# A change to a kernel

A Trainium2 kernel in raw Bass. Each change is traced through the code before it is run; then its result is given, and at the end why.

## The inputs

From the reference program:

~~~python
kernel_name = 'mk_xattn_ffn_d2_seqx_r4_53aaa3'
~~~

The reference program's inputs, by name, type and shape:

~~~text
x: float32 [4, 512, 256]
ctx_1024: float32 [4, 64, 256]
mask_1x1xSxS2_ik1: int32 [1, 1, 512, 64]
L0_xattn_tab_g: float32 [256]
L0_xattn_tab_b: float32 [256]
L0_xattn_vid_g: float32 [256]
L0_xattn_vid_b: float32 [256]
L0_xattn_Wq: float32 [256, 768]
L0_xattn_Wk: float32 [256, 768]
L0_xattn_Wv: float32 [256, 768]
L0_xattn_q_g: float32 [768]
L0_xattn_q_b: float32 [768]
L0_xattn_k_g: float32 [768]
L0_xattn_k_b: float32 [768]
L0_xattn_Wo: float32 [768, 256]
L0_xattn_bo: float32 [256]
L0_ffn_w1_w: float32 [1024, 256]
L0_ffn_w1_s: float32 [1024]
L0_ffn_w2_w: float32 [1024, 256]
L0_ffn_w2_s: float32 [1024]
L0_ffn_h1_w: float32 [1024, 1024]
L0_ffn_h1_s: float32 [1024]
L0_ffn_h2_w: float32 [1024, 1024]
L0_ffn_h2_s: float32 [1024]
L0_ffn_w3_w: float32 [256, 1024]
L0_ffn_w3_s: float32 [256]
L1_xattn_Wq: float32 [256, 256]
L1_xattn_bq: float32 [256]
L1_xattn_Wk: float32 [256, 256]
L1_xattn_bk: float32 [256]
L1_xattn_Wv: float32 [256, 256]
L1_xattn_bv: float32 [256]
L1_xattn_Wo: float32 [256, 256]
L1_xattn_bo: float32 [256]
L1_ffn_gate_w: float32 [256, 8]
L1_ffn_gate_b: float32 [8]
L1_ffn_w1: float32 [8, 256, 1024]
L1_ffn_b1: float32 [8, 1024]
L1_ffn_w2: float32 [8, 1024, 256]
L1_ffn_b2: float32 [8, 256]
~~~

## The kernel

This version passes the check below. Parts that the changes do not touch are left out, as marked.

~~~python
from contextlib import ExitStack
import numpy as np
import concourse.bass as bass
from concourse import mybir
F32 = mybir.dt.float32
F32R = mybir.dt.float32r
BF16 = mybir.dt.bfloat16
I32 = mybir.dt.int32
U32 = mybir.dt.uint32
ALU = mybir.AluOpType
ACT = mybir.ActivationFunctionType
AX = mybir.AxisListType
P = 128
B, S, D = 4, 512, 256
KEYS = 64
ROWS = B * KEYS
TT = S // P
# ... lines 18 to 24 left out
H1, DH1 = 16, 16
G1 = P // DH1
NG1 = H1 // G1
PAIRS1 = H1 // 2
# ... lines 29 to 56 left out
def after(eng, sem, turn, per_turn, n):
    eng.wait_ge(sem, turn * per_turn + (n + 1))
class Order:
# ... lines 60 to 64 left out
    def join(self):
        if self.turn is None:
            self.eng.wait_ge(self.sem, self.n)
        else:
            after(self.eng, self.sem, self.turn, self.per_turn, self.n)
    def step(self, ins):
        self.mark(ins)
        self.join()
    def end(self):
        assert self.n == self.per_turn, (self.n, self.per_turn)
def build(nc, x, ctxt, mask, cols_d, rows_d, const_d, wk0_d, wv0_d, wq0_d, wo0_d, wk1_d, wv1_d, wq1_d, wo1_d,
          fw1_d, fw2_d, fh1_d, fh2_d, fw3_d, gate_w_d, ew1_d, ew2_d, eb2_d, rows_d2, ffn_copy, out):
    top = ExitStack()
    with top:
        base = -(-nc.sbuf_base // 128) * 128
        def at(name, shape, kb, dt=F32):
            return nc.alloc_sbuf_tensor_at(name, shape, dt, offset=base + int(kb * 1024))
# ... lines 82 to 100 left out
        head_sum = at("head_sum", [P, TT, H1], 26.5)
# ... lines 102 to 137 left out
        mask_i = at("mask_i", [P, TT, KEYS], 173.5, I32)
        keep_f = at("keep_f", [P, TT, 2, KEYS], 174.5)
        qb_wide = at("qb_wide", [P, PAIRS, P], 177.5)
        w_mean = at("w_mean", [P, D], 180.5)
        f_ha = [at("f_ha_" + n, [P, KH, S], kb, F32R) for n, kb in (("hi", 125.5), ("lo", 141.5))]
        f_hb = [at("f_hb_" + n, [P, KH, S], kb, F32R) for n, kb in (("hi", 157.5), ("lo", 173.5))]
        f_xT = [at("f_xT_" + n, [P, KD, S], kb, F32R) for n, kb in (("hi", 157.5), ("lo", 161.5))]
# ... lines 145 to 151 stand in the diff
        c_oT = at("c_oT", [P, NG1, S], 150.5)
        k1_blocks = at("k1_blocks", [P, 2, NG1, HALF1, KEYS], 185.5)
        v1_blocks = at("v1_blocks", [P, 2, PAIRS1, 2 * DH1], 154.5)
        shift_in = at("shift_in", [P, NT], 203.625)
        shift_out = at("shift_out", [P, NT], 203.6875)
        ew2 = at("ew2", [P, E, KH, D], 37.5)
# ... lines 158 to 200 left out
        ps = top.enter_context(nc.psum_tensor("ps", [P, 8, 512], F32))
        def con(name, n):
            return const[:, CONST_AT[name]:CONST_AT[name] + n]
# ... lines 204 to 207 left out
        ident = con("ident", P)
# ... lines 209 to 220 left out
        f_tp_full, f_x_hi, f_x_lo, f_mm_full, f_act_out, f_up_taken, f_split, f_y_taken, f_var, f_norm, f_dve = (
# ... lines 222 to 243 left out
        def bit_steps(order, c, weights):
# ... lines 245 to 260 left out
            nc.vector.tensor_reduce(weight_bits_f[:, c:c + 1], bits[:, 0:n], AX.X, ALU.max).then_inc(f_bits_or, 1)
# ... lines 262 to 266 left out
        def take_bits(dve, c, bank):
            dve.wait_ge(f_bits_sum, c + 1)
            nc.vector.tensor_copy(inexact[:, c:c + 1], ps[:, bank, 0:1]).then_inc(f_checked, 1)
        def normalise(pool, dst, batch, done, done_turn, per_turn, first, src=x_res):
# ... lines 271 to 277 left out
            pool.tensor_tensor(dst, dst, wide(rstd_all[:, bass.ts(batch, TT)]), ALU.mult).then_inc(done, 1)
# ... lines 279 to 290 left out
        LAST = B - 1
        UNIT_BANKS = (1, 6, 7)
# ... lines 293 to 296 left out
        ACT_UNITS = VT_UNITS + B * VW_UNITS + 1
# ... lines 298 to 324 left out
        def attn0_gpsimd(pool):
# ... lines 326 to 334 left out
            def query_rstd(b):
# ... lines 336 to 338 left out
                pool.tensor_tensor(q_rstd[:], q_var[:], con("minus_half", TT), ALU.pow).then_inc(a_q_rstd, 1)
# ... lines 340 to 346 left out
            def divide(b, j):
                pool.wait_ge(a_inv, TT * b + j + 1)
                p = a_tok[:, b % 2, j, :].rearrange("p (n k) -> p n k", k=KEYS)
                pool.tensor_tensor(p, p, head_sum[:, j, 0:H0].unsqueeze(2).broadcast_to([P, H0, KEYS]), ALU.mult)\
                    .then_inc(a_prob, 1)
# ... lines 352 to 358 left out
            pool.sem_inc(f_y_taken, TT - 1)
# ... lines 360 to 392 left out
        def attn0_tensor(pe):
            def columns(b):
# ... lines 395 to 415 left out
            def scores(b, j):
                n = b * TT + j
                if n >= 2:
                    pe.wait_ge(a_s_taken, n - 1)
                for h in range(2):
                    for k in range(KD):
                        ins = nc.tensor.matmul(ps[:, 2 + 2 * (j % 2) + h, 0:HALF], a_xT[:, k, j * P:(j + 1) * P],
                                               m_all[:, b, k, h * HALF:(h + 1) * HALF],
                                               start=(k == 0), stop=(k == KD - 1))
                ins.then_inc(a_s_full, 1)
            def probabilities(b, first):
                if first == 0:
                    pe.wait_ge(a_prob, TT * (b + 1))
                    if b < LAST:
                        pe.wait_ge(a_q_var, b + 2)
                for g in range(first, first + 2):
                    if g >= 2 or b == LAST:
                        pe.wait_ge(a_pT_out, b * PAIRS + g - 1)
                    for j in range(TT):
                        ins = nc.tensor.transpose(ps[:, g % 2, j * P:(j + 1) * P],
                                                  a_tok[:, b % 2, j, g * P:(g + 1) * P], ident)
                    ins.then_inc(a_pT_full, 1)
# ... lines 438 to 454 left out
            def value_columns(u):
                bank = unit_bank(u)
# ... lines 457 to 464 left out
            def value_outputs(b, i):
                u = VT_UNITS + b * VW_UNITS + i
                bank = unit_bank(u)
# ... lines 468 to 565 left out
            bank = unit_bank(u)
# ... lines 567 to 572 left out
            for i in range(2):
                bank = unit_bank(u + 1 + i)
# ... lines 575 to 580 left out
            bank = unit_bank(u + 3)
# ... lines 582 to 613 left out
        def attn0_scalar(act):
# ... lines 615 to 622 left out
            def columns(b):
# ... lines 624 to 629 left out
            def exponential(b, j):
                act.wait_ge(a_sub, TT * b + j + 1)
                nc.scalar.activation(a_tok[:, b % 2, j, :], a_tok[:, b % 2, j, :], ACT.Exp).then_inc(a_exp, 1)
            def probabilities(b, first):
                for g in range(first, first + 2):
                    act.wait_ge(a_pT_full, PAIRS * b + g + 1)
                    if g == 0 and b:
                        act.wait_ge(a_o_full, TT * b)
                    nc.scalar.activation(a_pT[:, g, :], ps[:, g % 2, :], ACT.Identity).then_inc(a_pT_out, 1)
# ... lines 639 to 661 left out
            nc.scalar.activation(gram[:].rearrange("p k n -> p (k n)"), ps[:, 3, :], ACT.Identity).then_inc(p_g_out, 1)
# ... lines 663 to 669 left out
            for g in range(PAIRS):
                act.wait_ge(p_m_full, g + 1)
                nc.scalar.activation(m_all[:, :, :, 2 * g * KEYS:(2 * g + 1) * KEYS],
                                     ps[:, M_BANKS[g % 2][0], :].rearrange("p (c b k) -> p b c k", c=KD, b=B),
                                     ACT.Identity).then_inc(p_even, 1)
# ... lines 675 to 712 left out
        def attn0_vector(dve):
            order = Order(dve, p_dve)
            def x_stats(b):
# ... lines 716 to 722 left out
                nc.vector.tensor_scalar(var_eps[:, batch(b)], mean_var[:, batch(b), 1], 1.0 + EPS, EPS * EPS,
                                        ALU.mult, ALU.add).then_inc(a_xvar, 1)
            def products(b):
                for k in range(KD):
# ... lines 727 to 729 left out
                    nc.vector.tensor_tensor(a_sq[:, k, :], ps[:, k, :], a_xT[:, k, :], ALU.mult).then_inc(a_prod, 1)
# ... lines 731 to 736 left out
            def subtract_max(b, j):
# ... lines 738 to 748 left out
                heads = tok.rearrange("p (n k) -> p n k", k=KEYS)
                top_ = head_max[:, j, 0:H0]
# ... lines 751 to 753 left out
            def invert_sum(b, j):
                dve.wait_ge(a_exp, TT * b + j + 1)
                if b:
                    dve.wait_ge(a_prob, TT * (b - 1) + j + 1)
                sums = head_sum[:, j, 0:H0]
                order.step(nc.vector.tensor_reduce(
                    sums, a_tok[:, b % 2, j, :].rearrange("p (n k) -> p n k", k=KEYS), AX.X, ALU.add))
                nc.vector.reciprocal(sums, sums).then_inc(a_inv, 1)
            def residual(b, j):
                n = b * TT + j
                dve.wait_ge(a_o_full, n + 1)
                if j == 0:
                    dve.wait_ge(a_bo, b + 1)
                x_tile = x_res[:, n, :]
                nc.vector.tensor_tensor(x_tile, x_tile, ps[:, 7 - j % 2, 0:D], ALU.add).then_inc(a_o_taken, 1)
                dve.wait_ge(a_o_taken, n + 1)
                moments(order, n, [x_tile])
                add_eps(n).then_inc(a_var, 1)
# ... lines 772 to 779 left out
            for i, name in enumerate(("k_g", "k_b")):
                nc.vector.tensor_tensor(kq_cols[:, i * PAIRS:(i + 1) * PAIRS], cols[:, COLS[name]:COLS[name] + PAIRS],
                                        scaled[:, 0:PAIRS], ALU.mult).then_inc(p_cols, 1)
# ... lines 783 to 786 left out
            nc.vector.tensor_scalar(w_mean[:], ps[:, 3, 0:D], 1.0 / INNER, None, ALU.mult).then_inc(p_mean, 1)
# ... lines 788 to 796 left out
            for g in range(PAIRS):
                dve.wait_ge(p_kn_full, g // 2 + 1)
                dve.wait_ge(p_kq, 2 * (g // 2 + 1))
                nc.vector.tensor_scalar(kT[:, g, :], ps[:, 4 + g // 2, g % 2 * ROWS:(g % 2 + 1) * ROWS],
                                        col("k_g", g), col("k_b", g), ALU.mult, ALU.add).then_inc(p_kT, 1)
# ... lines 802 to 832 left out
            for b in range(B):
                dve.wait_ge(p_unit, ACT_UNITS + 1 + b // 2)
                bank = UNIT_BANKS[(ACT_UNITS + b // 2) % len(UNIT_BANKS)]
# ... lines 836 to 838 left out
            nc.vector.tensor_scalar(fillT[:], ps[:, UNIT_BANKS[(ACT_UNITS + 2) % len(UNIT_BANKS)], :], -1.0, MASKED,
                                    ALU.add, ALU.mult).then_inc(p_mask, 1)
# ... lines 841 to 885 left out
        def ring_free(pe, turn, n):
# ... lines 887 to 890 left out
            elif n < 2 * KH:
                after(pe, *((f_up_taken, turn, KH) if n % 2 else (f_act_out, turn, F_HID)), n // 2 + 1)
            else:
                after(pe, f_act_out, turn, F_HID, KH + n - 2 * KH + 1)
        F_MM = 4 * KH + TT
        RANK_AT, RANK_BANK = 2 * TT * E, (4, 5, 1, 5)
        LATE = 2
        g_act, g_own, g_end, hot_ready, expert_ready, token_ready, bf_ready, rank_full, lo_ready, hi_ready, \
            place_token, place_tile, place_full, weight_hot, weight_full, weight_ready, g_sub = (sem(n) for n in (
# ... lines 900 to 913 stand in the diff
            sp.wait_ge(a_o_full, NT)
            sp.wait_ge(f_bits_or, 1)
            sp.dma_start(fh2[:], ffn_copy[4]).then_inc(ld_h2, 16)
        def ffn_gpsimd(pool):
            for i in range(B):
                after(pool, f_tp_full, i, KD, KD)
# ... lines 920 to 932 left out
        def ffn_tensor(pe):
# ... lines 934 to 943 left out
            def step(one_pass, out, w, x, w_at, x_at, k, swap):
                for part in range(2):
                    wk = w[:, k, w_at].bitcast(F32R) if one_pass else w[:, k, w_at]
                    xk = x[part][:, k, x_at]
                    xk = xk if one_pass else xk.bitcast(F32)
                    ins = nc.tensor.matmul(out, *((xk, wk) if swap else (wk, xk)),
                                           start=(k == 0 and part == 0),
                                           stop=(k == w.shape[1] - 1 and part == 1))
                return ins
# ... lines 953 to 970 left out
            def columns(b):
# ... lines 972 to 982 left out
            first, second = pe.value_load(inexact[0:1, 0:1]), None
            for i in range(B):
# ... lines 985 to 1012 left out
                tokens = [slice(j * P, (j + 1) * P) for j in range(TT)]
# ... lines 1014 to 1036 left out
        def ffn_vector(dve):
            def columns(b):
# ... lines 1039 to 1045 left out
            for i in range(B):
                order = Order(dve, f_dve, i, F_HID + 3 * TT)
                for m in range(F_HID):
                    o = m % KH
                    raw = f_raw[:, m % 3, :]
                    if m < KH:
                        after(dve, f_mm_full, i, F_MM, 2 * o + 2)
                        after(dve, f_act_out, i, F_HID, m + 1)
                        nc.vector.scalar_tensor_tensor(raw, ps[:, ring_bank(2 * o + 1), :], col("w2_s", o), raw,
                                                       ALU.mult, ALU.mult).then_inc(f_up_taken, 1)
# ... lines 1056 to 1069 left out
                for j in range(TT):
                    after(dve, f_mm_full, i, F_MM, 4 * KH + j + 1)
                    x_tile = x_res[:, i * TT + j, :]
                    nc.vector.tensor_tensor(f_tmp[:, j % 2, :], ps[:, ring_bank(4 * KH + j), 0:D], row("s3"), ALU.mult)\
                        .then_inc(f_y_taken, 1)
                    after(dve, f_y_taken, i, TT, TT - 1 + j + 1)
                    if j == 0:
                        after(dve, f_norm, i, 2, 0)
                    order.step(nc.vector.tensor_tensor(x_tile, x_tile, f_tmp[:, j % 2, :], ALU.add))
                    moments(order, j, [x_tile])
                    add_eps(j).then_inc(f_var, 1)
                order.end()
# ... lines 1082 to 1089 stand in the diff
                ins.then_inc(c_x_full, 1)
        def attn1_queries(pe, b):
            pe.wait_ge(c_x_out, KD * (b + 1))
            for o in range(NG1):
                for k in range(KD):
                    ins = nc.tensor.matmul(ps[:, o, :], wq1[:, k, o * P:(o + 1) * P], first_or(c_xT, b)[:, k, :],
                                           start=(k == 0), stop=(k == KD - 1))
                ins.then_inc(c_q_full, 1)
        def attn1_columns_out(act, b):
            for k in range(KD):
                act.wait_ge(c_x_full, KD * b + k + 1)
                nc.scalar.activation(first_or(c_xT, b)[:, k, :], ps[:, k, :], ACT.Identity).then_inc(c_x_out, 1)
        def attn1_queries_out(act, b):
            for o in range(NG1):
                act.wait_ge(c_q_full, NG1 * b + o + 1)
                nc.scalar.activation(first_or(c_qT, b)[:, o, :], ps[:, o, :], ACT.Identity, scale=DH1 ** -0.5,
                                     bias=scaled[:, 2 * PAIRS + o:2 * PAIRS + o + 1]).then_inc(c_q_out, 1)
        def attn1_sync(sp):
            sp.wait_ge(c_s_full, TT)
            sp.dma_start(ew2[:], ew2_d.rearrange("e p k n -> p e k n")).then_inc(ld_ew, 16)
            rows_at = rows_d2.rearrange("(t p) d -> p t d", p=P)
            for b in range(B):
                tiles = slice(b * TT, (b + 1) * TT)
                sp.wait_ge(c_wo_taken, TT * (b + 1))
                sp.dma_start(rows_at[:, tiles, D:2 * D], x_res[:, tiles, :]).then_inc(rows_stored, 16)
                if b < LAST:
                    sp.wait_ge(c_xn, TT * (b + 1))
                else:
                    sp.wait_ge(c_xn_last, TT)
                sp.dma_start(rows_at[:, tiles, 0:D], xn_e[:, tiles, :]).then_inc(rows_stored, 16)
        def attn1_keys(pool, b):
            if b == 0:
                after(pool, f_mm_full, LAST, F_MM, 4 * KH)
            if b >= 2:
                pool.wait_ge(c_s_full, TT * (b - 1))
            for o in range(NG1):
                pool.tensor_tensor(k1_blocks[:, b % 2, o],
                                   k1T[:, o, b * KEYS:(b + 1) * KEYS].unsqueeze(1).broadcast_to([P, HALF1, KEYS]),
                                   con("kmask", HALF1).unsqueeze(2).broadcast_to([P, HALF1, KEYS]), ALU.mult)\
                    .then_inc(c_keys, 1)
        def attn1_gpsimd(pool):
            def values(b):
                if b == 0:
                    after(pool, f_mm_full, LAST, F_MM, F_MM)
                if b >= 2:
                    pool.wait_ge(c_pv_full, NG1 * (b - 1))
                for o in range(NG1):
                    pool.tensor_tensor(v1_blocks[:, b % 2, o * TT:(o + 1) * TT, :],
                                       v1[:, b, o * P:(o + 1) * P].rearrange("p (q c) -> p q c", c=2 * DH1),
                                       con("vmask", 2 * DH1).unsqueeze(1).broadcast_to([P, TT, 2 * DH1]), ALU.mult)\
                        .then_inc(c_values, 1)
            def add_bias(b):
                if b:
                    pool.wait_ge(c_z, TT * b)
# ... lines 1144 to 1154 stand in the diff
                rstd_pow(b * TT, TT).then_inc(c_norm, 1)
                pool.wait_ge(c_norm, b + 1)
                pool.tensor_tensor(shift_out[:, tiles], mean_var[:, tiles, 0], rstd[:, tiles], ALU.mult)\
                    .then_inc(c_shift, 1)
                pool.wait_ge(c_shift, 2 * b + 1)
                pool.tensor_scalar(shift_out[:, tiles], shift_out[:, tiles], -1.0, None, ALU.mult).then_inc(c_shift, 1)
# ... lines 1161 to 1166 stand in the diff
                    for dst, name in ((g_before, "before"), (g_ones, "ones")):
# ... lines 1168 to 1178 stand in the diff
        def attn1_tensor(pe):
            def scores(b, j):
                n = b * TT + j
                if j == 0:
                    pe.wait_ge(c_q_out, NG1 * (b + 1))
                    pe.wait_ge(c_keys, NG1 * (b + 1))
                if n == 0:
                    after(pe, f_act_out, LAST, F_HID, F_HID)
                if n == 1:
                    after(pe, f_y_taken, LAST, TT, TT - 1 + 2)
                if n >= 2:
                    pe.wait_ge(c_sub, n - 1)
                halves = [(ps[:, 2 + 2 * (j % 2) + r, :], slice(r * KEYS, (r + 1) * KEYS)) for r in range(2)]
                for o in range(NG1):
                    for bank, half in halves:
                        nc.tensor.matmul(bank[:, o * D:(o + 1) * D], first_or(c_qT, b)[half, o, j * P:(j + 1) * P],
                                         k1_blocks[half, b % 2, o].rearrange("p g k -> p (g k)"),
                                         start=(o == 0), stop=False)
                for bank, half in halves:
# ... lines 1198 to 1230 stand in the diff
                    ins = nc.tensor.matmul(ps[:, 7 - j % 2, 0:D], c_oT[:, o, j * P:(j + 1) * P], wo1[:, o, :],
                                           start=(o == 0), stop=(o == NG1 - 1))
                ins.then_inc(c_wo_full, 1)
            def gate_columns(b):
                pe.wait_ge(c_xn, TT * (b + 1))
                if b == 0:
                    pe.wait_ge(c_sub, TT * B)
                else:
                    pe.wait_ge(g_out, 2 * b)
                for h in range(2):
# ... lines 1241 to 1245 left out
                    ins.then_inc(g_tp, 1)
            def gate_logits(b):
                pe.wait_ge(g_out, 2 * (b + 1))
                if b >= 2:
                    pe.wait_ge(lo_ready, b - 1)
                for j in range(TT):
                    for k in range(KD):
                        ins = nc.tensor.matmul(ps[:, 4 + b % 2, j * E:(j + 1) * E], g_xT[:, j, k, :], gate_w[:, k, :],
                                               start=(k == 0), stop=(k == KD - 1))
                ins.then_inc(g_mm, 1)
# ... lines 1256 to 1261 stand in the diff
                    nc.tensor.matmul(ps[:, RANK_BANK[b], RANK_AT:RANK_AT + n * E], g_ones[:],
                                     g_hot[:, t, :].unsqueeze(1).broadcast_to([P, n, E]),
                                     start=(t == 0), stop=False)
            def ranks_inside(b):
                pe.wait_ge(hot_ready, b + 1)
                n = TT if b < LAST else TT + 1
# ... lines 1268 to 1274 left out
            def last_gate_columns(j):
                pe.wait_ge(c_xn_last, j + 1)
                if j >= 2:
                    pe.wait_ge(g_out, 2 * LAST + j - 1)
                for k in range(KD):
                    ins = nc.tensor.transpose(ps[:, 2 + j % 2, k * P:(k + 1) * P],
                                              xn_e[:, TT * LAST + j, k * P:(k + 1) * P], ident)
                ins.then_inc(g_tp, 1)
            def last_gate_logits(j):
                pe.wait_ge(g_out, 2 * LAST + j + 1)
                for k in range(KD):
# ... lines 1286 to 1344 stand in the diff
            ranks_before(LAST)
# ... lines 1346 to 1354 stand in the diff
                for j in range(TT):
                    t = b * TT + j
                    nc.scalar.activation(x_in[:, j, :], x_res[:, t, :], ACT.Identity, scale=rstd_all[:, t:t + 1],
                                         bias=shift_in[:, t:t + 1]).then_inc(c_z, 1)
            def rows_out(b, first=0, n=TT):
                act.wait_ge(c_shift, 2 * (b + 1))
# ... lines 1361 to 1376 stand in the diff
                    act.wait_ge(g_tp, 2 * b + h + 1)
                    if b:
                        act.wait_ge(g_mm, b)
# ... lines 1380 to 1416 stand in the diff
                act.wait_ge(g_mm, LAST)
                nc.scalar.activation(g_xT[:, j].rearrange("p k n -> p (k n)"), ps[:, 2 + j % 2, 0:D],
                                     ACT.Identity).then_inc(g_out, 1)
        def choose(order, b):
            tiles = slice(b * TT, (b + 1) * TT)
            e, eq, best, top_ = g_e[:, tiles, :], g_eq[:, tiles, :], g_max[:, tiles], g_top[:, tiles]
            order.eng.wait_ge(g_logits, b + 1)
            order.step(nc.vector.tensor_reduce(best, e, AX.X, ALU.max))
            order.step(nc.vector.tensor_tensor(eq, e, best.unsqueeze(2).broadcast_to([P, TT, E]), ALU.is_equal))
            order.step(nc.vector.tensor_tensor(eq, eq, con("down", E).unsqueeze(1).broadcast_to([P, TT, E]), ALU.mult))
            order.step(nc.vector.tensor_reduce(top_, eq, AX.X, ALU.max))
            nc.vector.tensor_tensor(g_hot[:, tiles, :], eq, top_.unsqueeze(2).broadcast_to([P, TT, E]), ALU.is_equal)\
                .then_inc(hot_ready, 1)
# ... lines 1430 to 1438 left out
        def spread_ranks(b):
            tiles = slice(b * TT, (b + 1) * TT)
            nc.vector.tensor_tensor(g_lo_hot[:, tiles, :], g_lo[:, tiles].unsqueeze(2).broadcast_to([P, TT, P]),
                                    con("count", P).unsqueeze(1).broadcast_to([P, TT, P]), ALU.is_equal)\
                .then_inc(lo_ready, 1)
        def attn1_vector(dve):
            s_order = Order(dve, c_s_own)
# ... lines 1446 to 1465 stand in the diff
                if j == 0:
                    dve.wait_ge(c_bo, b + 1)
                x_tile = x_res[:, n, :]
                nc.vector.tensor_tensor(x_tile, x_tile, ps[:, 7 - j % 2, 0:D], ALU.add).then_inc(c_wo_taken, 1)
                dve.wait_ge(c_wo_taken, n + 1)
                moments(r_order, n, [x_tile])
                add_eps(n).then_inc(c_var, 1)
            def last_rows_out(j):
                t = TT * LAST + j
                dve.wait_ge(c_norm, B - 1 + j + 1)
                center_scale(xn_e[:, t, :], x_res[:, t, :], t).then_inc(c_xn_last, 1)
            def gate_logits(b):
                bank = 4 + b % 2 if b < LAST else 0
                dve.wait_ge(g_mm, b + 1 if b < LAST else LAST + TT)
                nc.vector.tensor_tensor(
                    g_e[:, b * TT:(b + 1) * TT, :], ps[:, bank, 0:TT * E].rearrange("p (t e) -> p t e", e=E),
                    row("gate_b", E).unsqueeze(1).broadcast_to([P, TT, E]), ALU.add).then_inc(g_logits, 1)
            g_order = Order(dve, g_own)
            def rank(b):
# ... lines 1485 to 1536 stand in the diff
        def moe_sync(sp):
            sp.wait_ge(expert_ready, 1)
            for t in range(MT):
                u = t % TURN
                e = sp.value_load(expert[0:1, t:t + 1], min_val=0, max_val=E - 1)
                if t == 1:
# ... lines 1543 to 1550 left out
                sp.dma_start(eb2[:, u, :], eb2_d[bass.ts(e, 1), :].broadcast_to([P, D])).then_inc(e_b2[u], 16)
# ... lines 1552 to 1576 left out
        def moe_tensor(pe):
            def columns(t):
# ... lines 1579 to 1637 left out
        def moe_scalar(act):
# ... lines 1639 to 1642 left out
            nc.scalar.activation(g_ex[:], g_ex[:], ACT.Exp).then_inc(g_act, 1)
# ... lines 1644 to 1656 left out
        def moe_vector(dve):
# ... lines 1658 to 1696 left out
            nc.vector.tensor_scalar(token_in[:], g_who[:], -1.0, 0.0, ALU.add, ALU.max).then_inc(token_ready, 1)
            order.step(nc.vector.tensor_scalar(g_none[:], g_who[:], 0.5, NOBODY, ALU.is_lt, ALU.mult))
            order.step(nc.vector.tensor_tensor(g_who[:], g_none[:], g_who[:], ALU.add))
            nc.vector.tensor_scalar(token[:], g_who[:], -1.0, None, ALU.add).then_inc(token_ready, 1)
# ... lines 1701 to 1711 left out
            def columns(t):
# ... lines 1713 to 1718 left out
            nc.vector.tensor_tensor(weight[:], weight[:], g_weights[:, 0, :], ALU.add).then_inc(weight_ready, 1)
# ... lines 1720 to 1722 left out
            for t in range(MT):
# ... lines 1724 to 1734 left out
                nc.vector.scalar_tensor_tensor(ys[:, u, :], ys[:, u, :], weight[:, t:t + 1], xs[:, u, D:2 * D],
                                               ALU.mult, ALU.add).then_inc(e_y_out, 1)
# ... lines 1737 to 1823 left out
~~~

## The check

Each version is built for the chip and then run in the instruction-level simulator with its race detector on. The run must end, and the outputs must be finite and agree with the reference within bounds. A version can fail by a data race, a semaphore race, a deadlock, NaN or inf, wrong values, a read of memory that it has not written, or a refusal by the build. The simulator fills memory that was never written with NaN and refuses most reads of bytes that still belong to an earlier tile.

## Change 1, to the kernel above

~~~diff
--- before.py
+++ after.py
@@ -145,7 +145,8 @@
         f_raw = at("f_raw", [P, 3, S], 189.5)
         any_bits = [at(f"any_bits{c}", [P, BITS], kb, I32) for c, kb in ((0, 93.5), (1, 173.5))]
         f_tmp = at("f_tmp", [P, 2, D], 195.5)
-        c_tok = [at(f"c_tok{i}", [P, TT, H1, KEYS], kb) for i, kb in enumerate((157.5, 101.5))]
+        c_tok = at("c_tok", [P, TT, H1, KEYS], 157.5)
+        c_sums = at("c_sums", [P, NG1, S], 113.5)
         c_pT = at("c_pT", [P, PAIRS1, S], 117.5)
         c_xT = [at(f"c_xT{i}", [P, KD, S], kb) for i, kb in enumerate((37.5, 173.5))]
         c_qT = [at(f"c_qT{i}", [P, NG1, S], kb) for i, kb in enumerate((41.5, 177.5, 181.5))]
@@ -900,14 +901,13 @@
                 "g_act", "g_own", "g_end", "hot_ready", "expert_ready", "token_ready", "bf_ready", "rank_full",
                 "lo_ready", "hi_ready", "place_token", "place_tile", "place_full", "weight_hot", "weight_full",
                 "weight_ready", "g_sub"))
-        c_z, c_x_full, c_x_out, c_q_full, c_q_out, c_s_full, c_sub, c_exp, c_inv, c_prob, c_pT_full, c_pT_even, c_pT_odd, \
-            c_pv_full, c_pv_out, c_wo_full, c_wo_taken, c_keys, c_values, c_bo, c_var, c_norm, c_shift, c_xn, c_s_own, \
+        c_z, c_x_full, c_x_out, c_q_full, c_q_out, c_s_full, c_sub, c_pT_full, c_pT_out, c_pv_full, c_pv_out, c_inv, \
+            c_heads, c_half, c_wo_full, c_wo_taken, c_keys, c_values, c_bo, c_var, c_norm, c_shift, c_xn, c_s_own, \
             c_r_own, g_tp, g_out, g_mm, g_logits, c_xn_last = (sem(n) for n in (
-                "c_z", "c_x_full", "c_x_out", "c_q_full", "c_q_out", "c_s_full", "c_sub", "c_exp", "c_inv", "c_prob",
-                "c_pT_full", "c_pT_even", "c_pT_odd", "c_pv_full", "c_pv_out", "c_wo_full", "c_wo_taken", "c_keys",
-                "c_values", "c_bo", "c_var", "c_norm", "c_shift", "c_xn", "c_s_own", "c_r_own", "g_tp", "g_out", "g_mm",
-                "g_logits", "c_xn_last"))
-        PAIR_EVEN = PAIRS1 // 2
+                "c_z", "c_x_full", "c_x_out", "c_q_full", "c_q_out", "c_s_full", "c_sub", "c_pT_full", "c_pT_out",
+                "c_pv_full", "c_pv_out", "c_inv", "c_heads", "c_half", "c_wo_full", "c_wo_taken", "c_keys", "c_values",
+                "c_bo", "c_var", "c_norm", "c_shift", "c_xn", "c_s_own", "c_r_own", "g_tp", "g_out", "g_mm", "g_logits",
+                "c_xn_last"))
         def first_or(buffers, b):
             return buffers[0] if b == 0 else buffers[1 + b % (len(buffers) - 1)]
         def ffn_sync(sp):
@@ -1082,8 +1082,8 @@
         def attn1_columns(pe, b):
             if b:
                 pe.wait_ge(c_z, TT * b)
-            if b >= 3:
-                pe.wait_ge(c_pv_out, NG1 * (b - 2))
+            if b >= 2:
+                pe.wait_ge(c_pv_out, NG1 * (b - 1))
             for k in range(KD):
                 for j in range(TT):
                     ins = nc.tensor.transpose(ps[:, k, j * P:(j + 1) * P], x_in[:, j, k * P:(k + 1) * P], ident)
@@ -1144,11 +1144,11 @@
                 tiles = x_res[:, b * TT:(b + 1) * TT, :]
                 pool.tensor_tensor(tiles, tiles, row("bo1").unsqueeze(1).broadcast_to([P, TT, D]), ALU.add)\
                     .then_inc(c_bo, 1)
-            def divide(b, j):
-                pool.wait_ge(c_inv, TT * b + j + 1)
-                p = c_tok[b % 2][:, j]
-                pool.tensor_tensor(p, p, head_sum[:, j, :].unsqueeze(2).broadcast_to([P, H1, KEYS]), ALU.mult)\
-                    .then_inc(c_prob, 1)
+            def scale_heads(b):
+                for o in range(NG1):
+                    pool.wait_ge(c_pv_out, NG1 * b + o + 1)
+                    pool.wait_ge(c_inv, NG1 * b + o + 1)
+                    pool.tensor_tensor(c_oT[:, o, :], c_oT[:, o, :], c_sums[:, o, :], ALU.mult).then_inc(c_heads, 1)
             def rows_scale(b):
                 tiles = slice(b * TT, (b + 1) * TT)
                 pool.wait_ge(c_var, TT * (b + 1))
@@ -1161,6 +1161,8 @@
             for b in range(B):
                 if 1 <= b < LAST:
                     attn1_keys(pool, b + 1)
+                if b >= 1:
+                    scale_heads(b - 1)
                 add_bias(b)
                 values(b)
                 if b == 0:
@@ -1168,11 +1170,8 @@
                         pool.tensor_copy(dst[:], con(name, P)).then_inc(bf_ready, 1)
                     for first in (g_first_i, *g_first):
                         pool.memset(first[:, 0:E], 0.0).then_inc(bf_ready, 1)
-                for j in range(TT):
-                    divide(b, j)
-                if b >= 2:
-                    rows_scale(b - 2)
-            rows_scale(B - 2)
+                if b >= 1:
+                    rows_scale(b - 1)
             for j in range(TT):
                 pool.wait_ge(c_var, TT * LAST + j + 1)
                 rstd_pow(TT * LAST + j).then_inc(c_norm, 1)
@@ -1198,33 +1197,57 @@
                     ins = nc.tensor.matmul(bank, fillT[half, j * P:(j + 1) * P],
                                            each_key[half].rearrange("p g k -> p (g k)"), start=False, stop=True)
                 ins.then_inc(c_s_full, 1)
-            def probabilities(b, first, n):
-                if first == 0:
-                    pe.wait_ge(c_prob, TT * (b + 1))
-                    if b + 2 < B:
-                        pe.wait_ge(c_q_out, NG1 * (b + 3))
-                for m in range(first, first + n):
-                    if m >= 2:
-                        pe.wait_ge(c_pT_odd if m % 2 else c_pT_even, b * PAIR_EVEN + m // 2)
-                    for j in range(TT):
-                        ins = nc.tensor.transpose(ps[:, m % 2, j * P:(j + 1) * P],
-                                                  c_tok[b % 2][:, j, 2 * m:2 * m + 2, :].rearrange("p a k -> p (a k)"),
-                                                  ident)
+            def probabilities(b, j):
+                n = b * TT + j
+                pe.wait_ge(c_sub, n + 1)
+                if j == 0:
+                    if b < LAST:
+                        pe.wait_ge(c_q_out, NG1 * (b + 2))
+                    else:
+                        pe.wait_ge(c_pv_out, NG1 * b)
+                for h in range(2):
+                    if j:
+                        pe.wait_ge(c_pT_out, 2 * (n - 1) + h + 1)
+                    for m in range(TT):
+                        heads = c_tok[:, j, 8 * h + 2 * m:8 * h + 2 * m + 2, :].rearrange("p a k -> p (a k)")
+                        ins = nc.tensor.transpose(ps[:, h, m * P:(m + 1) * P], heads, ident)
                     ins.then_inc(c_pT_full, 1)
+            def heads_and_sums(b, o, columns, heads_out, sums_out):
+                for q in range(TT):
+                    m = q // 2 * TT + 2 * o + q % 2
+                    rows_ = slice(q * 2 * DH1, (q + 1) * 2 * DH1)
+                    nc.tensor.matmul(heads_out[rows_], v1_blocks[:, b % 2, o * TT + q, :], c_pT[:, m, columns],
+                                     start=True, stop=True)
+                for q in range(TT):
+                    m = q // 2 * TT + 2 * o + q % 2
+                    rows_ = slice(q * 2 * DH1, (q + 1) * 2 * DH1)
+                    ins = nc.tensor.matmul(sums_out[rows_], con("vmask", 2 * DH1), c_pT[:, m, columns],
+                                           start=True, stop=True)
+                return ins
             def heads(b):
                 pe.wait_ge(c_values, NG1 * (b + 1))
-                pe.wait_ge(c_pT_even, PAIR_EVEN * (b + 1))
-                pe.wait_ge(c_pT_odd, PAIR_EVEN * (b + 1))
+                pe.wait_ge(c_pT_out, 2 * TT * (b + 1))
+                if b:
+                    pe.wait_ge(c_wo_taken, TT * b)
+                else:
+                    after(pe, f_y_taken, LAST, TT, TT - 1 + TT)
                 for o in range(NG1):
-                    for q in range(TT):
-                        ins = nc.tensor.matmul(ps[q * 2 * DH1:(q + 1) * 2 * DH1, o, :],
-                                               v1_blocks[:, b % 2, o * TT + q, :],
-                                               c_pT[:, q // 2 * TT + 2 * o + q % 2, :], start=True, stop=True)
-                    ins.then_inc(c_pv_full, 1)
+                    heads_and_sums(b, o, slice(0, S), ps[:, o, :], ps[:, 6 + o, :]).then_inc(c_pv_full, 1)
+            def last_heads(hf):
+                if hf == 0:
+                    pe.wait_ge(c_values, NG1 * B)
+                    pe.wait_ge(c_sub, TT * LAST + 3)
+                pe.wait_ge(c_pT_out, 2 * TT * LAST + 4 * (hf + 1))
+                for o in range(NG1):
+                    bank = (2 if hf == 0 else 0) + o
+                    ins = heads_and_sums(LAST, o, slice(hf * D, (hf + 1) * D), ps[:, bank, 0:D], ps[:, bank, D:2 * D])
+                ins.then_inc(c_pv_full, 1)
             def project(b, j):
                 n = b * TT + j
-                if j == 0:
-                    pe.wait_ge(c_pv_out, NG1 * (b + 1))
+                if b < LAST:
+                    pe.wait_ge(c_heads, NG1 * (b + 1))
+                else:
+                    pe.wait_ge(c_half, j // 2 + 1)
                 if n >= 2:
                     pe.wait_ge(c_wo_taken, n - 1)
                 for o in range(NG1):
@@ -1256,6 +1279,8 @@
             def ranks_before(b):
                 if b == LAST:
                     pe.wait_ge(lo_ready, 2)
+                if b == 1:
+                    pe.wait_ge(g_logits, 2)
                 pe.wait_ge(hot_ready, b)
                 n = TT if b < LAST else TT + 1
                 for t in range(b * TT):
@@ -1286,59 +1311,61 @@
                     ins = nc.tensor.matmul(ps[:, 0, j * E:(j + 1) * E], g_xT[:, j, k, :], gate_w[:, k, :],
                                            start=(k == 0), stop=(k == KD - 1))
                 ins.then_inc(g_mm, 1)
-            for b in range(B):
+            for b in range(LAST):
                 scores(b, 0)
+                if b:
+                    heads(b - 1)
                 scores(b, 1)
-                if b < LAST:
-                    attn1_columns(pe, b + 1)
-                if b >= 2:
-                    project(b - 2, 0)
-                    project(b - 2, 1)
-                if b < LAST:
-                    attn1_queries(pe, b + 1)
+                attn1_columns(pe, b + 1)
+                attn1_queries(pe, b + 1)
                 scores(b, 2)
-                if b >= 1:
-                    probabilities(b - 1, 0, 2)
+                if b:
+                    project(b - 1, 0)
+                    project(b - 1, 1)
                 scores(b, 3)
-                if b >= 1:
-                    probabilities(b - 1, 2, 2)
-                if b >= 2:
-                    project(b - 2, 2)
-                if b >= 1:
-                    probabilities(b - 1, 4, 2)
-                if b >= 2:
-                    project(b - 2, 3)
-                if b >= 1:
-                    probabilities(b - 1, 6, 2)
-                    heads(b - 1)
-            project(B - 2, 0)
-            project(B - 2, 1)
+                probabilities(b, 0)
+                probabilities(b, 1)
+                if b:
+                    project(b - 1, 2)
+                probabilities(b, 2)
+                if b:
+                    project(b - 1, 3)
+                probabilities(b, 3)
+            scores(LAST, 0)
+            heads(LAST - 1)
+            scores(LAST, 1)
+            scores(LAST, 2)
+            probabilities(LAST, 0)
+            project(LAST - 1, 0)
+            probabilities(LAST, 1)
+            project(LAST - 1, 1)
+            scores(LAST, 3)
+            last_heads(0)
+            project(LAST - 1, 2)
+            probabilities(LAST, 2)
+            project(LAST - 1, 3)
+            probabilities(LAST, 3)
+            project(LAST, 0)
+            project(LAST, 1)
             gate_columns(0)
-            project(B - 2, 2)
-            project(B - 2, 3)
+            last_heads(1)
             gate_logits(0)
-            probabilities(LAST, 0, 4)
             gate_columns(1)
-            probabilities(LAST, 4, 2)
-            gate_logits(1)
-            probabilities(LAST, 6, 2)
             pe.wait_ge(bf_ready, 5)
             ranks_inside(0)
-            heads(LAST)
-            project(LAST, 0)
-            project(LAST, 1)
-            gate_columns(2)
             project(LAST, 2)
             project(LAST, 3)
+            gate_logits(1)
+            gate_columns(2)
             ranks_before(1)
             ranks_inside(1)
             gate_logits(2)
             last_gate_columns(0)
             last_gate_columns(1)
             last_gate_logits(0)
-            ranks_before(2)
             last_gate_columns(2)
             last_gate_logits(1)
+            ranks_before(2)
             ranks_inside(2)
             last_gate_columns(3)
             last_gate_logits(2)
@@ -1346,9 +1373,6 @@
             last_gate_logits(3)
             ranks_inside(LAST)
         def attn1_scalar(act):
-            def exponential(b, j):
-                act.wait_ge(c_sub, TT * b + j + 1)
-                nc.scalar.activation(c_tok[b % 2][:, j], c_tok[b % 2][:, j], ACT.Exp).then_inc(c_exp, 1)
             def rows_in(b):
                 act.wait_ge(shift_ready, b + 1)
                 act.wait_ge(c_x_full, KD * b)
@@ -1361,16 +1385,18 @@
                 for t in range(b * TT + first, b * TT + first + n):
                     nc.scalar.activation(xn_e[:, t, :], x_res[:, t, :], ACT.Identity, scale=rstd[:, t:t + 1],
                                          bias=shift_out[:, t:t + 1]).then_inc(c_xn, 1)
-            def probabilities(b, first, n):
-                for m in range(first, first + n):
-                    act.wait_ge(c_pT_full, PAIRS1 * b + m + 1)
-                    if m == 0 and b:
+            def exponentials(b, j):
+                for h in range(2):
+                    act.wait_ge(c_pT_full, 2 * (b * TT + j) + h + 1)
+                    if j == 0 and b:
                         act.wait_ge(c_pv_full, NG1 * b)
-                    nc.scalar.activation(c_pT[:, m, :], ps[:, m % 2, :], ACT.Identity)\
-                        .then_inc(c_pT_odd if m % 2 else c_pT_even, 1)
+                    nc.scalar.activation(c_pT[:, h * TT:(h + 1) * TT, j * P:(j + 1) * P],
+                                         ps[:, h, :].rearrange("p (m n) -> p m n", m=TT), ACT.Exp).then_inc(c_pT_out, 1)
             def heads(b):
                 for o in range(NG1):
                     act.wait_ge(c_pv_full, NG1 * b + o + 1)
+                    if b and o == 0:
+                        act.wait_ge(c_wo_full, TT * b)
                     nc.scalar.activation(c_oT[:, o, :], ps[:, o, :], ACT.Identity).then_inc(c_pv_out, 1)
             def gate_columns(b):
                 for h in range(2):
@@ -1380,37 +1406,27 @@
                     nc.scalar.activation(g_xT[:, 2 * h:2 * h + 2].rearrange("p j k n -> p (j k n)"),
                                          ps[:, 2 + h, :], ACT.Identity).then_inc(g_out, 1)
             rows_in(1)
-            for b in range(B):
-                if b < LAST:
-                    attn1_columns_out(act, b + 1)
-                exponential(b, 0)
-                exponential(b, 1)
-                if b < LAST:
-                    attn1_queries_out(act, b + 1)
+            for b in range(LAST):
+                if b:
+                    heads(b - 1)
+                attn1_columns_out(act, b + 1)
+                attn1_queries_out(act, b + 1)
                 if b + 2 < B:
                     rows_in(b + 2)
-                if b == LAST:
-                    rows_out(0)
-                if b >= 1:
-                    probabilities(b - 1, 0, 2)
-                exponential(b, 2)
-                if b >= 1:
-                    probabilities(b - 1, 2, 4)
-                exponential(b, 3)
-                if b >= 1:
-                    probabilities(b - 1, 6, 2)
-                    heads(b - 1)
+                for j in range(TT):
+                    exponentials(b, j)
+                    if b == LAST - 1 and j == 2:
+                        rows_out(0)
+            heads(LAST - 1)
+            exponentials(LAST, 0)
+            exponentials(LAST, 1)
+            exponentials(LAST, 2)
+            rows_out(1, 0, 2)
+            exponentials(LAST, 3)
+            rows_out(1, 2, 2)
             gate_columns(0)
-            probabilities(LAST, 0, 1)
-            rows_out(1, 0, 2)
-            probabilities(LAST, 2, 1)
-            rows_out(1, 2, 2)
             gate_columns(1)
-            probabilities(LAST, 4, 1)
-            probabilities(LAST, 6, 1)
-            rows_out(2, 0, 2)
-            heads(LAST)
-            rows_out(2, 2, 2)
+            rows_out(2)
             gate_columns(2)
             for j in range(TT):
                 act.wait_ge(g_tp, 2 * LAST + j + 1)
@@ -1446,20 +1462,29 @@
             r_order = Order(dve, c_r_own)
             def subtract_max(b, j):
                 dve.wait_ge(c_s_full, TT * b + j + 1)
-                if b >= 2:
-                    dve.wait_ge(c_pT_full, PAIRS1 * (b - 1))
+                if b:
+                    dve.wait_ge(c_pT_full, 2 * (TT * (b - 1) + j + 1))
                 logits = ps[:, 2 + 2 * (j % 2):4 + 2 * (j % 2), :].rearrange("p o (g k) -> p (o g) k", k=KEYS)
                 top_ = head_max[:, j, :]
                 s_order.step(nc.vector.tensor_reduce(top_, logits, AX.X, ALU.max))
-                nc.vector.tensor_tensor(c_tok[b % 2][:, j], logits, top_.unsqueeze(2).broadcast_to([P, H1, KEYS]),
+                nc.vector.tensor_tensor(c_tok[:, j], logits, top_.unsqueeze(2).broadcast_to([P, H1, KEYS]),
                                         ALU.subtract).then_inc(c_sub, 1)
-            def invert_sum(b, j):
-                dve.wait_ge(c_exp, TT * b + j + 1)
-                if b:
-                    dve.wait_ge(c_prob, TT * (b - 1) + j + 1)
-                sums = head_sum[:, j, :]
-                s_order.step(nc.vector.tensor_reduce(sums, c_tok[b % 2][:, j], AX.X, ALU.add))
-                nc.vector.reciprocal(sums, sums).then_inc(c_inv, 1)
+            def invert_sums(b):
+                for o in range(NG1):
+                    dve.wait_ge(c_pv_full, NG1 * b + o + 1)
+                    if b:
+                        dve.wait_ge(c_heads, NG1 * (b - 1) + o + 1)
+                    nc.vector.reciprocal(c_sums[:, o, :], ps[:, 6 + o, :]).then_inc(c_inv, 1)
+            def last_heads(hf):
+                dve.wait_ge(c_pv_full, NG1 * LAST + hf + 1)
+                dve.wait_ge(c_heads, NG1 * LAST)
+                dve.wait_ge(c_wo_full, TT * (LAST - 1) + 2 * (hf + 1))
+                tokens = slice(hf * D, (hf + 1) * D)
+                for o in range(NG1):
+                    bank = (2 if hf == 0 else 0) + o
+                    s_order.step(nc.vector.reciprocal(c_sums[:, o, tokens], ps[:, bank, D:2 * D]))
+                    ins = nc.vector.tensor_tensor(c_oT[:, o, tokens], ps[:, bank, 0:D], c_sums[:, o, tokens], ALU.mult)
+                ins.then_inc(c_half, 1)
             def residual(b, j):
                 n = b * TT + j
                 dve.wait_ge(c_wo_full, n + 1)
@@ -1485,52 +1510,45 @@
                 dve.wait_ge(rank_full, b + 1)
                 token_rank(g_order, b)
                 spread_ranks(b)
-            def last_probabilities(m):
-                dve.wait_ge(c_pT_full, PAIRS1 * LAST + m + 1)
-                dve.wait_ge(c_pv_full, NG1 * LAST)
-                nc.vector.tensor_copy(c_pT[:, m, :], ps[:, m % 2, :]).then_inc(c_pT_odd, 1)
-            for b in range(B):
+            for b in range(LAST):
                 subtract_max(b, 0)
+                if b:
+                    invert_sums(b - 1)
                 subtract_max(b, 1)
-                if b >= 2:
-                    residual(b - 2, 0)
-                invert_sum(b, 0)
                 subtract_max(b, 2)
-                if b >= 2:
-                    residual(b - 2, 1)
-                invert_sum(b, 1)
+                if b:
+                    residual(b - 1, 0)
                 subtract_max(b, 3)
-                invert_sum(b, 2)
-                if 2 <= b < LAST:
-                    residual(b - 2, 2)
-                invert_sum(b, 3)
-                if b == LAST:
-                    residual(b - 2, 2)
-                if b >= 2:
-                    residual(b - 2, 3)
-            residual(B - 2, 0)
-            residual(B - 2, 1)
-            residual(B - 2, 2)
-            last_probabilities(1)
-            residual(B - 2, 3)
-            gate_logits(0)
-            last_probabilities(3)
-            choose(g_order, 0)
-            last_probabilities(5)
-            gate_logits(1)
-            last_probabilities(7)
-            choose(g_order, 1)
-            rank(0)
+                if b:
+                    residual(b - 1, 1)
+                    residual(b - 1, 2)
+                    residual(b - 1, 3)
+            subtract_max(LAST, 0)
+            invert_sums(LAST - 1)
+            subtract_max(LAST, 1)
+            subtract_max(LAST, 2)
+            residual(LAST - 1, 0)
+            subtract_max(LAST, 3)
+            residual(LAST - 1, 1)
+            last_heads(0)
+            residual(LAST - 1, 2)
+            residual(LAST - 1, 3)
             residual(LAST, 0)
             residual(LAST, 1)
+            last_heads(1)
+            gate_logits(0)
+            choose(g_order, 0)
             last_rows_out(0)
+            last_rows_out(1)
             residual(LAST, 2)
-            last_rows_out(1)
             residual(LAST, 3)
             last_rows_out(2)
+            rank(0)
+            gate_logits(1)
+            last_rows_out(3)
+            choose(g_order, 1)
+            gate_logits(2)
             rank(1)
-            gate_logits(2)
-            last_rows_out(3)
             choose(g_order, 2)
             rank(2)
             gate_logits(LAST)
~~~

### Trace

1. The diff in order.
 - `c_tok` becomes one 16 KiB buffer at 157.5. `c_sums` [P,2,512] (4 KiB) is new at 113.5.
 - Semaphores `c_exp`, `c_prob`, `c_pT_even` and `c_pT_odd` go. `c_pT_out`, `c_heads` and `c_half` come.
 - `attn1_columns` waits `c_pv_out` at `NG1 * (b - 1)` from b=2.
 - Pool: `divide` becomes `scale_heads`, and `rows_scale` runs one batch behind.
 - PE: new `probabilities(b, j)`, `heads_and_sums` (banks 0,1 and 6,7), `last_heads` (2,3 then 0,1), `project` waits, a `g_logits` wait, and a new order.
 - ACT: `exponentials` reads PSUM into `c_pT`; `heads` waits `c_wo_full`; `rows_out` moves.
 - DVE: `subtract_max`, `invert_sums`, `last_heads`, and a new order.

2. Space. `c_tok` is 4·16·64·4 = 16384 B, 157.5 to 173.5. `c_sums` is 113.5 to 117.5, exactly where `c_pT` starts (117.5 to 133.5), and inside the old second `c_tok` (101.5 to 117.5). Its first write waits `c_pv_full` 1, after batch 1's first score, which gated the old buffer's first write. `c_pT` is now first written in batch 0, over `f_ha`. That ACT write waits `c_pT_full`. Its transposes follow every FFN matmul on PE and DVE's `c_sub`, so both engines are past the FFN. No early overwrite is visible.

3. Does the arithmetic survive? The transpose of tile j, half h, puts heads `8h+2m` and `8h+2m+1` in columns m·128. ACT writes pair 4h+m at token columns `j*P`. `heads_and_sums` reads m = q//2·4+2o+q%2; for o=0 that is 0,1,4,5, the old mapping. The vmask stationary sums 64 keys per head and repeats the sum over that head's 16 columns, so `c_sums` lines up with `c_oT` row by row. The maximum was subtracted first, so each sum holds an exp(0) = 1 and its reciprocal is finite. `c_sums` is written by reciprocal before Pool multiplies.

4. Does the new FFN wait exceed its supply? `after(pe, f_y_taken, LAST, TT, TT - 1 + TT)` asks 12+8 = 20. The printed DVE wait for the last y tile (i=3, j=3) asks 12+7+1 = 20 too, and DVE passes that before attention. The level is reachable and covers all y tiles, so banks 6 and 7 are drained.

5. Banks 0,1 in batches 0 to 2.
 - b=0: `attn1_columns(1)` follows `scores(0,0)`, which waited `c_q_out` 2. `probabilities(0,0)` waits `c_q_out` 4. Later tiles wait `c_pT_out` 2(n-1)+h+1, matching the exponential of the same half.
 - b=1: `heads(0)` waits `c_pT_out` 8, and `attn1_columns(2)` waits `c_pv_out` 2, so ACT has read both head banks.
 - LAST: `probabilities(3,0)` waits `c_pv_out` 6 = 2·3. Closed.

6. Banks 6,7. `heads(b)` waits `c_wo_taken` 4b. `project(b,0)` waits `c_heads` 2(b+1); Pool counts that only after `c_inv`, hence after DVE read the sums. In `heads`, the o=0 increment follows banks 0 and 6, while PE goes on to 1 and 7. PE completes matmuls in program order, as the Trainium skill's TensorE page states, so the last matmul's increment covers the group.

7. Buffers reused across batches. `c_tok` tile j waits `c_pT_full` 2(4(b-1)+j+1), its own earlier transposes. `c_pT` waits `c_pv_full` 2b. `c_oT` waits `c_wo_full` 4b, and those projections waited for Pool. `c_sums` slot o waits `c_heads` 2(b-1)+o+1. Each reader is named.

8. Can batch 1 lock up?
 - PE: scores 0, heads(0), scores 1 (`c_sub` 4), columns(2) (`c_z` 8 from `rows_in(2)` in ACT's b=0), queries(2), scores 2 (`c_sub` 5), project(0,0) (`c_heads` 2), project(0,1), scores 3 (`c_sub` 6).
 - Pool: keys(2) needs only `c_s_full` 4, then `scale_heads(0)`.
 - DVE inverts sums between subtracts 0 and 1, and takes residual 0 after subtract 2.
 - `rows_scale(0)` needs `c_var` 4 from residuals in this same batch; project(0,3) needs `c_wo_taken` 2, and residuals 0 and 1 need only the first two projections. No cycle.

9. `last_heads(0)` writes banks 2,3 after `c_sub` 15, the last reader of tile 2. It needs `c_pT_out` 28, tiles 0 and 1, which are columns 0:256. Heads and sums share a bank; each matmul has `start=True, stop=True`. By the Trainium skill's PSUM page, first_mm clears bits and not data, so the sums leave the heads intact. DVE waits `c_pv_full` 7, `c_heads` 6 and `c_wo_full` 10, which frees token columns 0:256 of `c_oT`. project(2,1) precedes this on PE. project(2,3) needs `c_wo_taken` 10, from residual(2,1), before `last_heads(0)` on DVE. It proceeds.

10. Does `gate_columns(0)` overwrite banks 2,3 under DVE? Its own waits, `c_xn` 4 and `c_sub` 16, do not cover DVE's new read. But `project(LAST,0)` stands before it on PE and waits `c_half` 1, counted on the second o's multiply. The o=0 multiply carries no increment, but VectorE is strict FIFO and an own-semaphore step lies between. Closed by `pe.wait_ge(c_half, j // 2 + 1)`.

11. `last_heads(1)` uses banks 0,1 after `c_pT_out` 32, when all exponentials are read. The next writers of 0 and 1 are `last_gate_logits` and ranks 2, both behind `project(LAST,2)` with `c_half` 2. DVE's second half waits `c_wo_full` 12.

12. Gate tail. Bank 4: ranks_inside(0) waits `hot_ready` 1; gate_logits(2) waits `lo_ready` 1. Bank 5: gate_logits(1) on PE, then ranks_before(1) waits the new `g_logits` 2; DVE gives that after rank(0), whose `rank_full` 1 precedes on PE. ranks_inside(1) needs `hot_ready` 2, from choose(1), which DVE places before gate_logits(2). ranks_before(LAST) waits `lo_ready` 2. ACT's `gate_columns(1)` waits `g_mm` 1, already issued. `last_rows_out(3)` needs `c_norm` 7, which follows residual(3,3). No cycle.

13. `rows_out(0)` moves to batch 2, needing `c_shift` 2 from Pool in batch 1. The address of `xn_e` is in left-out lines. Whether a left-out line still names a removed semaphore is also not shown. Operands are legal: Pool touches only SBUF, and ACT and DVE read PSUM.

14. Forecast: no fault follows from the printed lines. The riskiest new access is DVE's read of banks 2,3 before `gate_columns(0)`, closed by the `c_half` wait in `project`. The version should pass.

Verdict before the run: it passes the check (chance of passing: 85 in 100).

### Result

The version passed the check. It also gave the right result on a Trainium2 chip.

## Why change 1 passed

A near version failed with a data race:

~~~text
PsumBankConflict: PSUM bank conflict (core 0): DVE READ(ps) and the earlier PE WRITE(ps) both use PSUM bank 5, partitions 0-31, and nothing orders them: the earlier instruction is PE instruction #2496 and engine DVE is only synchronized with PE instructions through #2484.
Prior Instruction I-6335 :  PE Matmult out=[dt.float32@ps_set+2624:[[4096, 128], [1, 32]]] in=[dt.bfloat16@g_hot_179_set+24:[[128, 128], [0, 4], [1, 8]], dt.bfloat16@g_ones_146_set:[[128, 128], [1, 128]]] start_tensor_calc=False stop_tensor_calc=False tile_size=(128, 128) tile_position=(0, 0) 
[cut]
~~~

From that version to this one:

~~~diff
--- before.py
+++ after.py
@@ -1280,4 +1280,6 @@
                 if b == LAST:
                     pe.wait_ge(lo_ready, 2)
+                if b == 1:
+                    pe.wait_ge(g_logits, 2)
                 pe.wait_ge(hot_ready, b)
                 n = TT if b < LAST else TT + 1
~~~

The near version broke at PSUM bank 5. On PE, `gate_logits(1)` fills `ps[:, 4 + b % 2, ...]`, columns 0:32. DVE's `gate_logits(1)` reads them, and `ranks_before(1)` then writes the same bank at `RANK_AT` (columns 64:96).

In the kernel before the change, DVE ran `gate_logits(1)` before `residual(LAST, 0)`. PE reached `ranks_before(1)` only after `project(LAST, 2)`, which waited for `c_wo_taken` 13, that residual's increment. The change moves DVE's `gate_logits(1)` behind all four last residuals and `rank(0)`. `c_wo_taken` 13 therefore no longer covers the read. The `hot_ready` 1 wait in `ranks_before(1)` comes from `choose(0)`, which precedes the read on DVE in both orders, so it never covered it.

`pe.wait_ge(g_logits, 2)` restores the order. It can be met: the matmuls for `g_mm` 2 and `rank_full` 1 stand earlier on PE.

The near version lacks only that wait. Its message names the DVE read and PE's write at `ps_set+2624`, which is 5·512+64, with `g_hot` offset 24 (tile 3 of 8-wide tiles). The columns are disjoint. The rule, from the message and the Trainium skill's PSUM page, is that two engines must be ordered per bank and quadrant, not per byte.

The trace in hindsight. The forecast was right. Step 12 decided it: it placed PE's `ranks_before(1)` behind "the new `g_logits` 2" and showed that DVE can supply that count. The near run confirms that this wait is needed. Step 14 ranked banks 2,3 as the riskiest access; the only conflict with a run behind it is on bank 5. Step 13 left the address of `xn_e` and any left-out use of a removed semaphore open, and step 2 claimed only that no early overwrite was visible; the pass in the simulator settles these for the checker, and the correct result on the chip is evidence for that run.

To carry over. When a change reorders one engine's queue, check for each PSUM bank shared by two uses that the next writer's wait still comes after the moved read, even where the columns are disjoint.
